# Deeper softmax ring and a longer transpose lag in the attention pipeline of the decoder layer

A Trainium2 kernel in raw Bass, reviewed for correctness before it was run.

## The reference

~~~python
import numpy as np
import jax
import jax.numpy as jnp
def _softmax(x, axis=-1):
    return jax.nn.softmax(x, axis=axis)
def _gelu(x):
    return jax.nn.gelu(x, approximate=True)
def _silu(x):
    return jax.nn.silu(x)
def _sigmoid(x):
    return jax.nn.sigmoid(x)
def _layernorm(x, axis=-1, eps=1e-05):
    m = jnp.mean(x, axis=axis, keepdims=True)
    v = jnp.var(x, axis=axis, keepdims=True)
    return (x - m) / jnp.sqrt(v + eps)
def _scatter_add(tgt, idx, src, axis=0):
    return tgt.at[idx].add(src)
def _segment_sum(src, seg, n):
    return jax.ops.segment_sum(src, seg, n)
kernel_name = 'mk_decoder_postln_d1_seqx_r8_d68129'
def setup_inputs(seed: int=0):
    np.random.seed(seed)
    _w = jnp.asarray
    def _rec_inputs():
        import jax
        import jax.numpy as jnp
        _rk = jax.random.key(seed)
        x = 7.22e-05 + 1 * jax.random.normal(jax.random.fold_in(_rk, 1), (4, 256, 256), jnp.float32)
        _lenS = 256 - jax.random.randint(jax.random.fold_in(_rk, 7), (4,), 0, max(1, 256 // 4) + 1, jnp.int32)
        _lenS2 = 256 - jax.random.randint(jax.random.fold_in(_rk, 8), (4,), 0, max(1, 256 // 4) + 1, jnp.int32)
        _ctx_1024P = jax.random.normal(jax.random.fold_in(_rk, 11), (4, 16, 128), jnp.float32)
        _ctx_1024c = jax.random.dirichlet(jax.random.fold_in(_rk, 511), 0.3 * jnp.ones((16,), jnp.float32), (4, 256))
        _ctx_1024t = jnp.einsum('bsk,bkd->bsd', _ctx_1024c, _ctx_1024P)
        _ctx_1024t = _ctx_1024t * jax.lax.rsqrt(jnp.mean(jnp.square(_ctx_1024t)) + 1e-12) * 0.953939
        ctx_1024 = 2.81802e-05 + 1.00001 * (_ctx_1024t + 0.3 * jax.random.normal(jax.random.fold_in(_rk, 611), (4, 256, 128), jnp.float32))
        return (x, ctx_1024)
    x, ctx_1024 = _rec_inputs()
    def _L0_attn_setup():
        import jax, jax.numpy as jnp
        import numpy as np
        B, T, C = (1, 512, 256)
        H, HK, D = (16, 4, 128)
        W = 128
        THETA = 10000.0
        def sine_table(features, length, max_timescale):
            fraction = jnp.arange(0, features, 2, dtype=jnp.float32) / features
            timescale = max_timescale ** fraction
            ang = jnp.arange(length, dtype=jnp.float32)[:, None] / timescale[None, :]
            ang = jnp.concatenate([ang, ang], axis=-1)
            return (jnp.sin(ang), jnp.cos(ang))
        def rotate_half(x):
            x1, x2 = jnp.split(x, 2, axis=-1)
            return jnp.concatenate([-x2, x1], axis=-1)
        def apply_rope(u, sin, cos):
            return u * cos[None, :, None, :] + rotate_half(u) * sin[None, :, None, :]
        key = jax.random.key(seed)
        ks = jax.random.split(key, 5)
        std = 0.02
        return {'x': jax.random.normal(ks[0], (B, T, C), jnp.float32), 'q_kernel': jax.random.normal(ks[1], (C, H * D), jnp.float32) * std, 'k_kernel': jax.random.normal(ks[2], (C, HK * D), jnp.float32) * std, 'v_kernel': jax.random.normal(ks[3], (C, HK * D), jnp.float32) * std, 'out_kernel': jax.random.normal(ks[4], (H * D, C), jnp.float32) * std}
    _L0_attn_all = _L0_attn_setup()
    _L0_attn_in = {k: v for k, v in _L0_attn_all.items() if k in ('q_kernel', 'k_kernel', 'v_kernel', 'out_kernel')}
    del _L0_attn_all
    def _L0_xattn_setup():
        import jax, jax.numpy as jnp
        import numpy as np
        key = jax.random.key(seed)
        ks = jax.random.split(key, 6)
        B, L, N, C, D = (8, 64, 256, 128, 128)
        return {'teacher_logits': jax.random.normal(ks[0], (B, L, N), dtype=jnp.float32), 'teacher_features': jax.random.normal(ks[1], (B, N, C), dtype=jnp.float32), 'Wq': jax.random.normal(ks[2], (D, C), dtype=jnp.float32) * (1.0 / np.sqrt(C)), 'bq': jnp.zeros((D,), dtype=jnp.float32), 'Wk': jax.random.normal(ks[3], (D, C), dtype=jnp.float32) * (1.0 / np.sqrt(C)), 'bk': jnp.zeros((D,), dtype=jnp.float32)}
    _L0_xattn_all = _L0_xattn_setup()
    _L0_xattn_in = {k: v for k, v in _L0_xattn_all.items() if k in ('Wq', 'bq', 'Wk', 'bk')}
    del _L0_xattn_all
    def _L0_ffn_setup():
        import jax, jax.numpy as jnp
        import numpy as np
        D_MODEL, D_FF, NS, NR, KR = (256, 176, 2, 16, 4)
        B, S = (4, 256)
        def _moe_forward(u, shared_w1, shared_b1, shared_w2, shared_b2, routed_w1, routed_b1, routed_w2, routed_b2, centroids, bias):
            b, s, d = u.shape
            flat = u.reshape(-1, d)
            T = flat.shape[0]
            h = jax.nn.relu(jnp.einsum('td,ndf->ntf', flat, shared_w1) + shared_b1[:, None, :])
            shared_out = jnp.einsum('ntf,nfd->td', h, shared_w2) + shared_b2.sum(0)
            out = flat + shared_out
            scores = jax.nn.sigmoid(flat @ centroids.T) + bias
            vals, idx = jax.lax.top_k(scores, KR)
            gating = jnp.zeros_like(scores).at[jnp.arange(T)[:, None], idx].set(vals)
            gating = gating / jnp.clip(gating.sum(-1, keepdims=True), 1e-08)
            def step(acc, ew):
                w1, b1, w2, b2, g = ew
                hj = jax.nn.relu(flat @ w1 + b1)
                yj = hj @ w2 + b2
                return (acc + yj * g[:, None], None)
            rout0 = jnp.zeros_like(flat)
            rout, _ = jax.lax.scan(step, rout0, (routed_w1, routed_b1, routed_w2, routed_b2, gating.T))
            return (out + rout).reshape(b, s, d)
        key = jax.random.key(seed)
        ks = jax.random.split(key, 10)
        s1 = 1.0 / np.sqrt(D_MODEL)
        s2 = 1.0 / np.sqrt(D_FF)
        return {'u': jax.random.normal(ks[0], (B, S, D_MODEL), dtype=jnp.float32), 'shared_w1': jax.random.normal(ks[1], (NS, D_MODEL, D_FF), dtype=jnp.float32) * s1, 'shared_b1': jnp.zeros((NS, D_FF), dtype=jnp.float32), 'shared_w2': jax.random.normal(ks[2], (NS, D_FF, D_MODEL), dtype=jnp.float32) * s2, 'shared_b2': jnp.zeros((NS, D_MODEL), dtype=jnp.float32), 'routed_w1': jax.random.normal(ks[3], (NR, D_MODEL, D_FF), dtype=jnp.float32) * s1, 'routed_b1': jnp.zeros((NR, D_FF), dtype=jnp.float32), 'routed_w2': jax.random.normal(ks[4], (NR, D_FF, D_MODEL), dtype=jnp.float32) * s2, 'routed_b2': jnp.zeros((NR, D_MODEL), dtype=jnp.float32), 'centroids': jax.random.normal(ks[5], (NR, D_MODEL), dtype=jnp.float32) * s1, 'bias': jnp.zeros((NR,), dtype=jnp.float32)}
    _L0_ffn_all = _L0_ffn_setup()
    _L0_ffn_in = {k: v for k, v in _L0_ffn_all.items() if k in ('shared_w1', 'shared_b1', 'shared_w2', 'shared_b2', 'routed_w1', 'routed_b1', 'routed_w2', 'routed_b2', 'centroids', 'bias')}
    del _L0_ffn_all
    return {'x': x, 'ctx_1024': ctx_1024, 'L0_attn_q_kernel': _L0_attn_in['q_kernel'], 'L0_attn_k_kernel': _L0_attn_in['k_kernel'], 'L0_attn_v_kernel': _L0_attn_in['v_kernel'], 'L0_attn_out_kernel': _L0_attn_in['out_kernel'], 'L0_xattn_Wq': _L0_xattn_in['Wq'], 'L0_xattn_bq': _L0_xattn_in['bq'], 'L0_xattn_Wk': _L0_xattn_in['Wk'], 'L0_xattn_bk': _L0_xattn_in['bk'], 'L0_ffn_shared_w1': _L0_ffn_in['shared_w1'], 'L0_ffn_shared_b1': _L0_ffn_in['shared_b1'], 'L0_ffn_shared_w2': _L0_ffn_in['shared_w2'], 'L0_ffn_shared_b2': _L0_ffn_in['shared_b2'], 'L0_ffn_routed_w1': _L0_ffn_in['routed_w1'], 'L0_ffn_routed_b1': _L0_ffn_in['routed_b1'], 'L0_ffn_routed_w2': _L0_ffn_in['routed_w2'], 'L0_ffn_routed_b2': _L0_ffn_in['routed_b2'], 'L0_ffn_centroids': _L0_ffn_in['centroids'], 'L0_ffn_bias': _L0_ffn_in['bias']}
def reference(x, ctx_1024, L0_attn_q_kernel, L0_attn_k_kernel, L0_attn_v_kernel, L0_attn_out_kernel, L0_xattn_Wq, L0_xattn_bq, L0_xattn_Wk, L0_xattn_bk, L0_ffn_shared_w1, L0_ffn_shared_b1, L0_ffn_shared_w2, L0_ffn_shared_b2, L0_ffn_routed_w1, L0_ffn_routed_b1, L0_ffn_routed_w2, L0_ffn_routed_b2, L0_ffn_centroids, L0_ffn_bias):
    import jax
    import jax.numpy as jnp
    def _L0_attn_ref(x, q_kernel, k_kernel, v_kernel, out_kernel):
        import jax, jax.numpy as jnp
        import numpy as np
        B, T, C = (1, 512, 256)
        H, HK, D = (16, 4, 128)
        W = 128
        THETA = 10000.0
        def sine_table(features, length, max_timescale):
            fraction = jnp.arange(0, features, 2, dtype=jnp.float32) / features
            timescale = max_timescale ** fraction
            ang = jnp.arange(length, dtype=jnp.float32)[:, None] / timescale[None, :]
            ang = jnp.concatenate([ang, ang], axis=-1)
            return (jnp.sin(ang), jnp.cos(ang))
        def rotate_half(x):
            x1, x2 = jnp.split(x, 2, axis=-1)
            return jnp.concatenate([-x2, x1], axis=-1)
        def apply_rope(u, sin, cos):
            return u * cos[None, :, None, :] + rotate_half(u) * sin[None, :, None, :]
        b, t, c = x.shape
        q = jnp.dot(x, q_kernel).reshape(b, t, H, D)
        k = jnp.dot(x, k_kernel).reshape(b, t, HK, D)
        v = jnp.dot(x, v_kernel).reshape(b, t, HK, D)
        sin, cos = sine_table(D, t, THETA)
        q = apply_rope(q, sin, cos)
        k = apply_rope(k, sin, cos)
        rep = H // HK
        k = jnp.repeat(k, rep, axis=2)
        v = jnp.repeat(v, rep, axis=2)
        nb = t // W
        qb = q.reshape(b, nb, W, H, D)
        kb = k.reshape(b, nb, W, H, D)
        vb = v.reshape(b, nb, W, H, D)
        pad = ((0, 0), (1, 0), (0, 0), (0, 0), (0, 0))
        kp = jnp.pad(kb, pad)
        vp = jnp.pad(vb, pad)
        kw = jnp.concatenate([kp[:, :-1], kp[:, 1:]], axis=2)
        vw = jnp.concatenate([vp[:, :-1], vp[:, 1:]], axis=2)
        scale = 1.0 / np.sqrt(D)
        scores = jnp.einsum('bnqhd,bnkhd->bnhqk', qb, kw).astype(jnp.float32) * scale
        p = jnp.arange(W)[:, None]
        j = jnp.arange(2 * W)[None, :]
        base = (j >= p) & (j <= p + W)
        blk = jnp.arange(nb)[:, None, None]
        mask = base[None] & ((blk > 0) | (j[None] >= W))
        scores = jnp.where(mask[None, :, None], scores, jnp.float32(-1e+30))
        probs = jax.nn.softmax(scores, axis=-1).astype(v.dtype)
        ob = jnp.einsum('bnhqk,bnkhd->bnqhd', probs, vw)
        out = ob.reshape(b, t, H * D)
        return jnp.dot(out, out_kernel)
    def _L0_xattn_ref(teacher_logits, teacher_features, Wq, bq, Wk, bk):
        import jax, jax.numpy as jnp
        import numpy as np
        query = jnp.einsum('bnc,dc->bnd', teacher_features, Wq) + bq
        key = jnp.einsum('bnc,dc->bnd', teacher_features, Wk) + bk
        energy = jnp.einsum('bnd,bmd->bnm', query, key)
        attention = jax.nn.softmax(energy, axis=-1)
        x_m = jnp.einsum('bln,bmn->blm', teacher_logits, attention)
        return x_m
    def _L0_ffn_ref(u, shared_w1, shared_b1, shared_w2, shared_b2, routed_w1, routed_b1, routed_w2, routed_b2, centroids, bias):
        import jax, jax.numpy as jnp
        import numpy as np
        D_MODEL, D_FF, NS, NR, KR = (256, 176, 2, 16, 4)
        B, S = (4, 256)
        def _moe_forward(u, shared_w1, shared_b1, shared_w2, shared_b2, routed_w1, routed_b1, routed_w2, routed_b2, centroids, bias):
            b, s, d = u.shape
            flat = u.reshape(-1, d)
            T = flat.shape[0]
            h = jax.nn.relu(jnp.einsum('td,ndf->ntf', flat, shared_w1) + shared_b1[:, None, :])
            shared_out = jnp.einsum('ntf,nfd->td', h, shared_w2) + shared_b2.sum(0)
            out = flat + shared_out
            scores = jax.nn.sigmoid(flat @ centroids.T) + bias
            vals, idx = jax.lax.top_k(scores, KR)
            gating = jnp.zeros_like(scores).at[jnp.arange(T)[:, None], idx].set(vals)
            gating = gating / jnp.clip(gating.sum(-1, keepdims=True), 1e-08)
            def step(acc, ew):
                w1, b1, w2, b2, g = ew
                hj = jax.nn.relu(flat @ w1 + b1)
                yj = hj @ w2 + b2
                return (acc + yj * g[:, None], None)
            rout0 = jnp.zeros_like(flat)
            rout, _ = jax.lax.scan(step, rout0, (routed_w1, routed_b1, routed_w2, routed_b2, gating.T))
            return (out + rout).reshape(b, s, d)
        return _moe_forward(u, shared_w1, shared_b1, shared_w2, shared_b2, routed_w1, routed_b1, routed_w2, routed_b2, centroids, bias)
    x = _layernorm(x + _L0_attn_ref(x, L0_attn_q_kernel, L0_attn_k_kernel, L0_attn_v_kernel, L0_attn_out_kernel), axis=-1)
    x = _layernorm(x + _L0_xattn_ref(x, ctx_1024, L0_xattn_Wq, L0_xattn_bq, L0_xattn_Wk, L0_xattn_bk), axis=-1)
    x = _layernorm(x + _L0_ffn_ref(x, L0_ffn_shared_w1, L0_ffn_shared_b1, L0_ffn_shared_w2, L0_ffn_shared_b2, L0_ffn_routed_w1, L0_ffn_routed_b1, L0_ffn_routed_w2, L0_ffn_routed_b2, L0_ffn_centroids, L0_ffn_bias), axis=-1)
    return x
_drawn_inputs = setup_inputs
def setup_inputs(seed=0):
    import zlib
    import numpy as np
    out = dict(_drawn_inputs(seed))
    spreads = {'L0_xattn_bq': (0.0, 0.1),
     'L0_xattn_bk': (0.0, 0.8),
     'L0_ffn_shared_b1': (0.0, 0.1),
     'L0_ffn_shared_b2': (0.0, 0.1),
     'L0_ffn_routed_b1': (0.0, 0.542),
     'L0_ffn_routed_b2': (0.0, 0.368),
     'L0_ffn_bias': (0.0, 0.1)}
    factors = {'L0_attn_q_kernel': 4.944, 'L0_attn_k_kernel': 5.504}
    for name, (base, spread) in spreads.items():
        noise = np.random.default_rng([zlib.crc32(name.encode()), seed]).standard_normal(out[name].shape)
        drawn = base * np.exp(spread * noise) if base else spread * noise
        out[name] = jnp.asarray(drawn.astype(out[name].dtype))
    for name, factor in factors.items():
        out[name] = (out[name] * factor).astype(out[name].dtype)
    return out
~~~

## The kernel before

This version passed the check below.

Parts that the change does not touch are left out, as marked.

~~~python
from contextlib import ExitStack
import numpy as np
import concourse.bass as bass
from concourse import mybir
F32 = mybir.dt.float32
F32R = mybir.dt.float32r
ALU = mybir.AluOpType
ACT = mybir.ActivationFunctionType
AX = mybir.AxisListType
P = 128
B, T, C = 4, 256, 256
KC = C // P
TT = T // P
NT = B * TT
H, HK, D = 16, 4, 128
G = H // HK
W = 128
SCALE = float(1.0 / np.sqrt(D))
MASKED = -1e30
CX = 128
NS, NR, KR, FF = 2, 16, 4, 176
NE = NS + NR
F = NE * FF
NC = -(-F // P)
LAST = F - (NC - 1) * P
GB = 16
EPS = 1e-5
THETA = 10000.0
N = B * T
HALF = 512
NEVER = -3e38
SLOTS = ["x0", "x1", "k0", "k1", "q0", "q1", "v0", "v1", "q2", "q3", "q4", "q5", "q6", "q7"]
NSLOT = len(SLOTS)
ROPES = [s for s in SLOTS if s[0] in "kq"]
NROPE = len(ROPES)
SPLITS = [s for s in SLOTS if s[0] in "xv"]
NSPLIT = len(SPLITS)
STEP_SLOTS = {0: ["q2"], 2: ["q3"], 4: ["q4"], 6: ["q5"], 8: ["q6"], 10: ["q7"]}
NEXT_SLOTS = {12: ["x0"], 13: ["x1"], 16: ["k0"], 17: ["k1"], 18: ["q0"], 19: ["q1"], 20: ["v0"], 21: ["v1"]}
STEPS = H + 6
AHEAD = 2
def due(i, lag):
    g, rest = divmod(i - lag, G)
    return g if rest == 0 and 0 <= g < HK else None
def slot_count(b, s):
    return NSLOT * b + SLOTS.index(s) + 1
def rope_count(b, s):
    return NROPE * b + ROPES.index(s) + 1
def split_count(b, s):
    return NSPLIT * b + SPLITS.index(s) + 1
def head_count(b, h):
    return H * b + h + 1 + AHEAD
def place(engine, name):
    return ORDER[engine].index(name) + 1
def pv_count(b, g, blk):
    return 2 * HK * b + 2 * g + blk + 2
def rope_tables():
    fraction = np.arange(0, D, 2, dtype=np.float32) / np.float32(D)
    timescale = np.float32(THETA) ** fraction
    angle = np.arange(T, dtype=np.float32)[:, None] / timescale[None, :]
    cos, sin = np.cos(angle).T, np.sin(angle).T
    cos_t = np.concatenate([cos, cos], 0)
    sin_t = np.concatenate([-sin, sin], 0)
    two = lambda a: np.ascontiguousarray(np.concatenate([a, a], 1), dtype=np.float32)
    return two(cos_t), two(sin_t)
def window_mask():
    p, j = np.arange(W)[:, None], np.arange(2 * W)[None, :]
    return np.where((j >= p) & (j <= p + W), np.float32(0), np.float32(MASKED)).astype(np.float32)
def decoder_layer(nc, x, ctx_in, wq, wk, wv, wo, xwq, xbq, xwk, xbk, sw1, sb1, sw2, sb2,
                  rw1, rb1, rw2, rb2, cent, gbias, cos_c, sin_c, mask_c, ident_c, out, gates_d):
    es = ExitStack()
    with es:
        def sb(name, shape, dt=F32, where=es):
            return where.enter_context(nc.sbuf_tensor(name, shape, dt))
        def sem(name):
            return es.enter_context(nc.semaphore(name))
        bank = [es.enter_context(nc.psum_tensor(f"bank{i}", [P, HALF], F32)) for i in range(8)]
        proj_bank, score_bank, prob_bank = bank[0:2], bank[2:4], bank[4:6]
        pv_bank, attn_bank = bank[6], bank[7]
        ident = sb("ident", [P, P])
        res = sb("res", [P, NT, C])
        ln_stats = sb("ln_stats", [P, NT, 6])
        ln_mv = sb("ln_mv", [P, NT, 2])
        ln_var = sb("ln_var", [P, NT])
        ln_std = sb("ln_std", [P, NT])
        ln_rstd = sb("ln_rstd", [P, NT])
        att = ExitStack()
        stage = sb("stage", [P, 4, 1024], F32, att)
        wq_hi = sb("wq_hi", [P, KC, H * D], F32R, att)
        wq_lo = sb("wq_lo", [P, KC, H * D], F32R, att)
        wk_hi = sb("wk_hi", [P, KC, HK * D], F32R, att)
        wk_lo = sb("wk_lo", [P, KC, HK * D], F32R, att)
        wv_hi = sb("wv_hi", [P, KC, HK * D], F32R, att)
        wv_lo = sb("wv_lo", [P, KC, HK * D], F32R, att)
        wo_hi = sb("wo_hi", [P, H, C], F32R, att)
        wo_lo = sb("wo_lo", [P, H, C], F32R, att)
        cos_t = sb("cos_t", [P, HALF], F32, att)
        sin_t = sb("sin_t", [P, HALF], F32, att)
        mask = sb("mask", [P, 2 * W], F32, att)
        xb = sb("xb", [P, TT, C], F32, att)
        xT_hi = sb("xT_hi", [P, KC, T], F32R, att)
        xT_lo = sb("xT_lo", [P, KC, T], F32R, att)
        keyT = sb("keyT", [P, HK, T], F32, att)
        queryT = sb("queryT", [P, 4, 2, T], F32, att)
        v_hi = sb("v_hi", [P, TT, HK * D], F32R, att)
        v_lo = sb("v_lo", [P, TT, HK * D], F32R, att)
        swapped = sb("swapped", [P, 2, HALF], F32, att)
        by_cos = sb("by_cos", [P, 2, HALF], F32, att)
        by_sin = sb("by_sin", [P, 2, HALF], F32, att)
        scores = sb("scores", [P, 2, 3 * W], F32, att)
        top = sb("top", [P, 2, 2], F32, att)
        ntop = sb("ntop", [P, 2, 2], F32, att)
        probs = sb("probs", [P, 2, 3 * W], F32, att)
        psums = sb("psums", [P, 2, 2], F32, att)
        rsums = sb("rsums", [P, 2, 2], F32, att)
        nprobs = sb("nprobs", [P, 2, 3 * W], F32, att)
        pT_hi = sb("pT_hi", [P, 2, 3, G, W], F32R, att)
        pT_lo = sb("pT_lo", [P, 2, 3, G, W], F32R, att)
        oT_hi = sb("oT_hi", [P, 2, HALF], F32R, att)
        oT_lo = sb("oT_lo", [P, 2, HALF], F32R, att)
        att.close()
        w1_raw = sb("w1_raw", [P, KC, F])
        w2_raw = sb("w2_raw", [P, NC, C])
        assert KC * F + NC * C <= 4096 + 2 * KC * (H + 2 * HK) * D
        ctx_sb = sb("ctx_sb", [P, NT, CX])
        xw = sb("xw", [P, 2, CX])
        xb_cols = sb("xb_cols", [P, 2])
        ctxT = sb("ctxT", [P, N])
        xwT = sb("xwT", [P, 2, D])
        xqT = sb("xqT", [P, N])
        xkT = sb("xkT", [P, N])
        e_ntop = sb("e_ntop", [P, B, 2])
        e_exp = sb("e_exp", [P, B, 2, T])
        e_sum = sb("e_sum", [P, B, 2])
        e_rsum = sb("e_rsum", [P, B, 2])
        attT = sb("attT", [P, B, KC, T])
        x1 = sb("x1", [P, NT, C])
        x1T = sb("x1T", [P, B, KC, T])
        x2 = sb("x2", [P, NT, C])
        x2T = sb("x2T", [P, KC, N])
        x2T_hi = sb("x2T_hi", [P, KC, N], F32R)
        x2T_lo = sb("x2T_lo", [P, KC, N], F32R)
        cent_sb = sb("cent_sb", [NR, C])
        centT = sb("centT", [P, KC, NR])
        gbias_sb = sb("gbias_sb", [P, NR])
        sig = sb("sig", [P, NT, NR])
        SC = NR + 4
# ... lines 148 to 175 left out
        scored, score_read, top_done = sem("scored"), sem("score_read"), sem("top_done")
        exp_done, rsum_done, norm_done = sem("exp_done"), sem("rsum_done"), sem("norm_done")
        turned, pT_hi_done, pT_done = sem("turned"), sem("pT_hi_done"), sem("pT_done")
        pv_done, oT_hi_done, oT_done = sem("pv_done"), sem("oT_hi_done"), sem("oT_done")
        attn_done, res_done = sem("attn_done"), sem("res_done")
# ... lines 181 to 200 left out
        PIECES = [(wk_v, wk_hi[:], wk_lo[:], KC), (wv_v, wv_hi[:], wv_lo[:], KC)]
# ... lines 202 to 204 left out
        K_PIECE, V_PIECE, Q_PIECE, O_PIECE = 0, 1, 2, 6
# ... lines 206 to 209 left out
        def _(sp):
            sp.dma_start(ident[:], ident_c).then_inc(ld_ident, 16)
            sp.dma_start(xb[:], x[0].rearrange("(t p) c -> p t c", p=P)).then_inc(ld_xb, 16)
            for n in range(4):
# ... lines 214 to 222 left out
            with sp.Fori(0, B - 1) as b:
                sp.wait_ge(projected, slot_count(b, "x1"))
                sp.dma_start(xb[:], x[bass.ds(b + 1, 1)].rearrange("a (t p) c -> p (a t) c", p=P)).then_inc(ld_xb, 16)
            sp.wait_ge(projected, slot_count(B - 1, "q7"))
# ... lines 227 to 234 left out
            SF = NS * FF
# ... lines 236 to 288 left out
        def _(e):
# ... lines 290 to 293 left out
            def slot(b, s):
                n, kind, j = SLOTS.index(s), s[0], int(s[1])
                o = proj_bank[n % 2]
                if not (isinstance(b, int) and b == 0 and n < 2):
                    e.wait_ge(emptied, slot_count(b, s) - 2)
                if kind == "x":
                    e.wait_ge(ld_xb, 16 * (b + 1))
                    for t in range(TT):
                        mm = nc.tensor.transpose(o[:, t * P:(t + 1) * P], xb[:, t, j * P:(j + 1) * P], ident[:])
                elif kind == "v":
                    e.wait_ge(w_lo, V_PIECE + 1)
                    for k in range(KC):
                        tok = slice(j * P, (j + 1) * P)
                        mm = three(o[:], xT_hi[:, k, tok], xT_lo[:, k, tok], wv_hi[:, k, :], wv_lo[:, k, :],
                                   k == 0, k == KC - 1)
                else:
                    wh, wl = (wk_hi, wk_lo) if kind == "k" else (wq_hi, wq_lo)
                    e.wait_ge(w_lo, K_PIECE + 1 if kind == "k" else Q_PIECE + j // 2 + 1)
                    e.wait_ge(emptied, slot_count(b, "x1"))
                    for a in range(2):
                        for k in range(KC):
                            f = slice((2 * j + a) * D, (2 * j + a + 1) * D)
                            mm = three(o[:, a * T:(a + 1) * T], wh[:, k, f], wl[:, k, f],
                                       xT_hi[:, k, :], xT_lo[:, k, :], k == 0, k == KC - 1)
                mm.then_inc(projected, 1)
            def score(b, h):
                s = h // 2
                e.wait_ge(rope_add, rope_count(b, f"q{s}"))
                e.wait_ge(score_read, head_count(b, h - 2))
                q = queryT[:, s % 4, h % 2, :]
                o = score_bank[h % 2]
                nc.tensor.matmul(o[:, 0:W], q[:, 0:W], keyT[:, h // G, 0:W], start=True, stop=True)
                nc.tensor.matmul(o[:, W:3 * W], q[:, W:2 * W], keyT[:, h // G, :],
                                 start=True, stop=True).then_inc(scored, 1)
            def turn(b, h):
                e.wait_ge(norm_done, head_count(b, h))
                e.wait_ge(pT_done, head_count(b, h - 2))
                for k in range(3):
                    mm = nc.tensor.transpose(prob_bank[h % 2][:, k * W:(k + 1) * W],
                                             nprobs[:, h % 2, k * W:(k + 1) * W], ident[:])
                mm.then_inc(turned, 1)
            def values(b, g, blk):
                if blk == 0:
                    e.wait_ge(pT_done, head_count(b, G * g + G - 1))
                    e.wait_ge(emptied, slot_count(b, "v1"))
                e.wait_ge(oT_done, pv_count(b, g, blk) - 1)
                f = slice(g * D, (g + 1) * D)
                kinds = [0] if blk == 0 else [1, 2]
                for kind in kinds:
                    t = 0 if kind < 2 else 1
                    mm = three(pv_bank[:], v_hi[:, t, f], v_lo[:, t, f],
                               pT_hi[:, g % 2, kind, :, :].rearrange("p a q -> p (a q)"),
                               pT_lo[:, g % 2, kind, :, :].rearrange("p a q -> p (a q)"),
                               kind == kinds[0], kind == kinds[-1])
                mm.then_inc(pv_done, 1)
            def project_out(b, g, blk):
                if g == 0 and blk == 0:
                    e.wait_ge(res_done, b + 1)
                e.wait_ge(w_lo, O_PIECE + g + 1)
                e.wait_ge(oT_done, pv_count(b, g, blk))
                for a in range(G):
                    q = slice(a * W, (a + 1) * W)
                    mm = three(attn_bank[:, blk * C:(blk + 1) * C], oT_hi[:, blk, q], oT_lo[:, blk, q],
                               wo_hi[:, G * g + a, :], wo_lo[:, G * g + a, :],
                               g == 0 and blk == 0 and a == 0, g == HK - 1 and a == G - 1,
                               skip_group_check=True)
                if g == HK - 1 and blk == 1:
                    mm.then_inc(attn_done, 1)
            def batch(b, more):
                for i in range(STEPS):
                    if i < H:
                        score(b, i)
                    for s in STEP_SLOTS.get(i, []):
                        slot(b, s)
                    if more:
                        for s in NEXT_SLOTS.get(i, []):
                            slot(b + 1, s)
                    if 2 <= i < H + 2:
                        turn(b, i - 2)
                    for blk in range(2):
                        if (g := due(i, 6 + blk)) is not None:
                            values(b, g, blk)
                    for blk in range(2):
                        if (g := due(i, 8 + blk)) is not None:
                            project_out(b, g, blk)
            e.wait_ge(ld_ident, 16)
            for s in SLOTS[:8]:
                slot(0, s)
            with e.Fori(0, B - 1) as b:
                batch(b, True)
            batch(B - 1, False)
            n = [0]
            def step(mm, name):
                assert ORDER["pe"][n[0]] == name, (ORDER["pe"][n[0]], name)
                n[0] += 1
                mm.then_inc(pe, 1)
            def after(engine, name):
                e.wait_ge({'act': act, 'dve': dve}[engine], place(engine, name))
            e.wait_ge(ld_ctx, 16 * 5)
            e.wait_ge(res_done, B + 1)
            for h in range(2):
                for t in range(4):
                    mm = nc.tensor.transpose(bank[2 + h][:, t * P:(t + 1) * P], ctx_sb[:, 4 * h + t, :], ident[:])
                step(mm, f"ctxT {h}")
            for a in range(2):
                mm = nc.tensor.transpose(bank[0][:, a * D:(a + 1) * D], xw[:, a, :], ident[:])
            step(mm, "xwT")
            after("act", "ctxT 0"), after("act", "xwT"), after("dve", "ctxT 1")
            for a in range(2):
                for h in range(2):
                    o = bank[[0, 1, 4, 5][2 * a + h]]
                    mm = nc.tensor.matmul(o[:], xwT[:, a, :], ctxT[:, h * HALF:(h + 1) * HALF], start=True, stop=True)
                    step(mm, f"xp {a} {h}")
            after("act", "xqT 1"), after("dve", "xkT 1")
            E_BANK = [2, 3, 0, 1]
# ... lines 409 to 414 left out
            for b in range(B):
                after("dve", f"e_norm {b}")
                o = bank[[4, 5, 6, 7][b]]
                for k in range(KC):
                    for t in range(TT):
                        mm = nc.tensor.transpose(o[:, k * T + t * P:k * T + (t + 1) * P],
                                                 e_exp[:, b, t, k * P:(k + 1) * P], ident[:])
                step(mm, f"attT {b}")
            for b in range(B):
                after("dve", f"x1 {2 * b + 1}")
                for k in range(KC):
                    for t in range(TT):
                        mm = nc.tensor.transpose(bank[b][:, k * T + t * P:k * T + (t + 1) * P],
                                                 x1[:, TT * b + t, k * P:(k + 1) * P], ident[:])
                step(mm, f"x1T {b}")
            for b in range(B):
# ... lines 431 to 438 left out
            for k in range(KC):
                nc.tensor.transpose(bank[0][:, k * NR:(k + 1) * NR],
                                    cent_sb[:, k * P:(k + 1) * P], ident[0:NR, 0:NR])
            mm = nc.tensor.transpose(bank[0][:, 64:64 + NC], b1_rows[:], ident[0:NC, 0:NC])
            step(mm, "smallT")
            after("act", "smallT")
            for b in range(B):
                after("dve", f"x2 {2 * b + 1}")
                for k in range(KC):
                    for t in range(TT):
                        mm = nc.tensor.transpose(bank[b][:, k * T + t * P:k * T + (t + 1) * P],
                                                 x2[:, TT * b + t, k * P:(k + 1) * P], ident[:])
                step(mm, f"x2T {b}")
            for b in range(B):
# ... lines 453 to 459 left out
            for t in range(NT):
                mm = nc.tensor.transpose(bank[5 + t // 4][0:NR, (t % 4) * P:(t % 4 + 1) * P], gates[:, t, :], ident[:])
            step(mm, "gatesT")
            z_bank = [[bank[0], bank[1]], [bank[2], bank[3]]]
# ... lines 464 to 502 left out
            for t in range(NT):
                if t == 0:
                    after("act", "yT 0"), after("dve", "yT 0")
                if t == 4:
                    after("act", "yT 1"), after("dve", "yT 1")
                for d in range(KC):
                    mm = nc.tensor.transpose(bank[t // 2][:, (t % 2) * C + d * P:(t % 2) * C + (d + 1) * P],
                                             yT[:, d, t * P:(t + 1) * P], ident[:])
                if t % 2:
                    step(mm, f"y {t // 2}")
        @block.scalar
        def _(e):
            def piece(n):
                e.wait_ge(ld_stage[n % 4], 16 * (n // 4 + 1))
                nc.scalar.copy(PIECES[n][1], stage_view(n)).then_inc(w_hi, 1)
            def slot(b, s):
                n, kind, j = SLOTS.index(s), s[0], int(s[1])
                o = proj_bank[n % 2]
                e.wait_ge(projected, slot_count(b, s))
                if kind == "x":
                    nc.scalar.copy(xT_hi[:, j, :], o[:, 0:T]).then_inc(split_hi, 1)
                elif kind == "v":
                    nc.scalar.copy(v_hi[:, j, :], o[:]).then_inc(split_hi, 1)
                else:
                    r = ROPES.index(s)
                    if not (isinstance(b, int) and b == 0 and r < 2):
                        e.wait_ge(rope_mul, rope_count(b, s) - 2)
                    half = D // 2
                    nc.scalar.copy(swapped[0:half, r % 2, :], o[half:D, :])
                    nc.scalar.copy(swapped[half:D, r % 2, :], o[0:half, :]).then_inc(swap_done, 1)
            def softmax_exp(b, h):
                u = h % 2
                e.wait_ge(top_done, head_count(b, h))
                e.wait_ge(norm_done, head_count(b, h - 2))
                nc.scalar.activation(probs[:, u, 0:W], scores[:, u, 0:W], ACT.Exp, bias=ntop[:, u, 0:1],
                                     scale=SCALE, accum_out=psums[:, u, 0:1])
                nc.scalar.activation(probs[:, u, W:3 * W], scores[:, u, W:3 * W], ACT.Exp, bias=ntop[:, u, 1:2],
                                     scale=SCALE, accum_out=psums[:, u, 1:2]).then_inc(exp_done, 1)
            def probs_hi(b, h):
                e.wait_ge(turned, head_count(b, h))
                nc.scalar.copy(pT_hi[:, (h // G) % 2, :, h % G, :],
                               prob_bank[h % 2][:, 0:3 * W].rearrange("p (k q) -> p k q", k=3)).then_inc(pT_hi_done, 1)
            def heads_hi(b, g, blk):
                e.wait_ge(pv_done, pv_count(b, g, blk))
                nc.scalar.copy(oT_hi[:, blk, :], pv_bank[:]).then_inc(oT_hi_done, 1)
            def batch(b, more):
                for i in range(STEPS):
                    if i < H:
                        softmax_exp(b, i)
                    for s in STEP_SLOTS.get(i, []):
                        slot(b, s)
                    if more:
                        for s in NEXT_SLOTS.get(i, []):
                            slot(b + 1, s)
                    if 2 <= i < H + 2:
                        probs_hi(b, i - 2)
                    for blk in range(2):
                        if (g := due(i, 6 + blk)) is not None:
                            heads_hi(b, g, blk)
            e.sem_inc(exp_done, AHEAD)
            e.sem_inc(pT_hi_done, AHEAD)
            e.sem_inc(oT_hi_done, 1)
            e.sem_inc(pv_done, 1)
            slot(0, "x0"), slot(0, "x1")
            piece(0)
            piece(1)
            piece(2)
            for s in SLOTS[2:8]:
                slot(0, s)
            for m in range(3, len(PIECES)):
                piece(m)
            with e.Fori(0, B - 1) as b:
                batch(b, True)
            batch(B - 1, False)
            n = [0]
            def step(ins, name):
                assert ORDER["act"][n[0]] == name, (ORDER["act"][n[0]], name)
                n[0] += 1
                ins.then_inc(act, 1)
            def after(name):
                e.wait_ge(pe, place("pe", name))
            def after_dve(name):
                e.wait_ge(dve, place("dve", name))
            after("ctxT 0")
            step(nc.scalar.copy(ctxT[:, 0:HALF], bank[2][:]), "ctxT 0")
            after("xwT")
            step(nc.scalar.copy(xwT[:].rearrange("p a d -> p (a d)"), bank[0][:, 0:2 * D]), "xwT")
            for h in range(2):
                after(f"xp 0 {h}")
                step(nc.scalar.activation(xqT[:, h * HALF:(h + 1) * HALF], bank[h][:], ACT.Identity,
                                          bias=xb_cols[:, 0:1]), f"xqT {h}")
            for b in range(B):
                after_dve(f"e_top {b}")
                for t in range(TT):
                    ins = nc.scalar.activation(e_exp[:, b, t, :], bank[[2, 3, 0, 1][b]][:, t * T:(t + 1) * T], ACT.Exp,
                                               bias=e_ntop[:, b, t:t + 1], accum_out=e_sum[:, b, t:t + 1])
                step(ins, f"e_exp {b}")
            for b in range(B):
# ... lines 601 to 621 left out
            def relu(c, par, h, n=P):
                e.wait_ge(z_done, 2 * c + h + 1)
                e.sem_inc(act_passed, 1)
                nc.scalar.activation(hid[0:n, par, h * HALF:(h + 1) * HALF], bank[2 * par + h][0:n, :], ACT.Relu,
                                     bias=b1_cols[0:n, bass.ds(c, 1)]).then_inc(relu_done, 1)
            def hid_high(c, par, h, n=P):
                e.wait_ge(gated, 2 * c + h + 1)
                cols = slice(h * HALF, (h + 1) * HALF)
                nc.scalar.copy(hid_hi[0:n, par, cols], hid[0:n, par, cols]).then_inc(hid_hi_done, 1)
            def high_parts(c, par, nxt=None, n=P, n_next=P):
                relu(c, par, 0, n), relu(c, par, 1, n)
                if nxt is not None:
                    split_w1(nxt, 1 - par, n_next)
                hid_high(c, par, 0, n), hid_high(c, par, 1, n)
                if nxt is not None:
                    e.wait_ge(y_done, nxt - 1)
                    split_w2(nxt, 1 - par, n_next)
# ... lines 639 to 655 left out
        def _(e):
# ... lines 657 to 660 left out
            def slot(b, s):
                n, kind, j = SLOTS.index(s), s[0], int(s[1])
                o = proj_bank[n % 2]
                if kind in "xv":
                    e.wait_ge(split_hi, split_count(b, s))
                    if kind == "x":
                        low(xT_lo[:, j, :], o[:, 0:T], xT_hi[:, j, :]).then_inc(emptied, 1)
                    else:
                        low(v_lo[:, j, :], o[:], v_hi[:, j, :]).then_inc(emptied, 1)
                    return
                r = ROPES.index(s)
                e.wait_ge(swap_done, rope_count(b, s))
                if not (isinstance(b, int) and b == 0 and r < 2):
                    e.wait_ge(rope_add, rope_count(b, s) - 2)
                nc.vector.tensor_tensor(by_cos[:, r % 2, :], o[:], cos_t[:], ALU.mult).then_inc(emptied, 1)
                nc.vector.tensor_tensor(by_sin[:, r % 2, :], swapped[:, r % 2, :], sin_t[:], ALU.mult).then_inc(rope_mul, 1)
            def mask_and_top(b, h):
                u = h % 2
                e.wait_ge(scored, H * b + h + 1)
                e.wait_ge(exp_done, head_count(b, h - 2))
                e.sem_inc(dve_passed, 1)
                o = score_bank[u]
                nc.vector.tensor_tensor_reduce(scores[:, u, 0:W], o[:, 0:W], mask[:, W:2 * W], 1.0, NEVER,
                                               ALU.add, ALU.max, top[:, u, 0:1])
                nc.vector.tensor_tensor_reduce(scores[:, u, W:3 * W], o[:, W:3 * W], mask[:], 1.0, NEVER,
                                               ALU.add, ALU.max, top[:, u, 1:2]).then_inc(score_read, 1)
                e.wait_ge(score_read, head_count(b, h))
                nc.vector.tensor_scalar(ntop[:, u, :], top[:, u, :], -SCALE, None, ALU.mult).then_inc(top_done, 1)
            def recip(b, h):
                e.wait_ge(exp_done, head_count(b, h))
                nc.vector.reciprocal(rsums[:, h % 2, :], psums[:, h % 2, :]).then_inc(rsum_done, 1)
            def probs_lo(b, h):
                e.wait_ge(pT_hi_done, head_count(b, h))
                g = (h // G) % 2
                low(pT_lo[:, g, :, h % G, :], prob_bank[h % 2][:, 0:3 * W].rearrange("p (k q) -> p k q", k=3),
                    pT_hi[:, g, :, h % G, :]).then_inc(pT_done, 1)
            def heads_lo(b, g, blk):
                e.wait_ge(oT_hi_done, pv_count(b, g, blk))
                low(oT_lo[:, blk, :], pv_bank[:], oT_hi[:, blk, :]).then_inc(oT_done, 1)
            def residual(b):
                e.wait_ge(attn_done, b + 1)
                r = res[:, bass.ds(b * TT, TT), :]
                nc.vector.tensor_tensor(r, attn_bank[:].rearrange("p (t c) -> p t c", t=TT), r, ALU.add).then_inc(res_done, 1)
            def batch(b, more):
                for i in range(STEPS):
                    if i < H:
                        mask_and_top(b, i)
                    if 1 <= i < H + 1:
                        recip(b, i - 1)
                    for s in STEP_SLOTS.get(i, []):
                        slot(b, s)
                    if more:
                        for s in NEXT_SLOTS.get(i, []):
                            slot(b + 1, s)
                    if 2 <= i < H + 2:
                        probs_lo(b, i - 2)
                    for blk in range(2):
                        if (g := due(i, 6 + blk)) is not None:
                            heads_lo(b, g, blk)
                residual(b)
            for s in (score_read, top_done, rsum_done, pT_done):
                e.sem_inc(s, AHEAD)
            for s in (oT_done, res_done):
                e.sem_inc(s, 1)
            slot(0, "x0"), slot(0, "x1")
            piece(0)
            piece(1)
            piece(2)
            e.wait_ge(ld_tables, 48)
            for s in SLOTS[2:8]:
                slot(0, s)
            for m in range(3, len(PIECES)):
                piece(m)
            e.wait_ge(ld_res, 16)
            with e.Fori(0, B - 1) as b:
                batch(b, True)
            batch(B - 1, False)
            n = [0]
            def step(ins, name):
                assert ORDER["dve"][n[0]] == name, (ORDER["dve"][n[0]], name)
                n[0] += 1
                ins.then_inc(dve, 1)
            def after(name):
                e.wait_ge(pe, place("pe", name))
            def after_act(name):
                e.wait_ge(act, place("act", name))
            def settle():
                e.wait_ge(dve, n[0])
            def ln_sums(src, which, tiles, tag):
# ... lines 750 to 756 left out
                step(nc.vector.tensor_scalar(ln_var[:, a:z], ln_mv[:, a:z, 1:2].rearrange("p t a -> p (t a)"),
                                             EPS, None, ALU.add), f"var {tag}")
            def ln_apply(dst, src, which, tiles, tag):
                after_act(f"std {tag}")
                a, z = tiles[0], tiles[-1] + 1
                step(nc.vector.reciprocal(ln_rstd[:, a:z], ln_std[:, a:z]), f"rstd {tag}")
                settle()
                for t in tiles:
# ... lines 765 to 771 left out
            for h in range(2):
                after(f"xp 1 {h}")
                step(nc.vector.tensor_scalar(xkT[:, h * HALF:(h + 1) * HALF], bank[4 + h][:], xb_cols[:, 1:2], None,
                                             ALU.add), f"xkT {h}")
            for b in range(B):
# ... lines 777 to 779 left out
            for b in range(B):
                after_act(f"e_exp {b}")
                step(nc.vector.reciprocal(e_rsum[:, b, :], e_sum[:, b, :]), f"e_rsum {b}")
                settle()
                for t in range(TT):
                    ins = nc.vector.tensor_scalar(e_exp[:, b, t, :], e_exp[:, b, t, :], e_rsum[:, b, t:t + 1], None, ALU.mult)
                step(ins, f"e_norm {b}")
            ln_apply(x1, res, 1, range(NT), "1")
            for b in range(B):
                after(f"xm {b}")
                tiles = slice(TT * b, TT * (b + 1))
                step(nc.vector.tensor_tensor(res[:, tiles, :], bank[4 + b][:].rearrange("p (t c) -> p t c", t=TT),
                                             x1[:, tiles, :], ALU.add), f"xres {b}")
            nc.vector.memset(choice[:, :, NR:SC], NEVER)
            step(nc.vector.memset(gatesT[:], 1.0), "gates ready")
# ... lines 795 to 823 left out
            settle()
            step(nc.vector.tensor_scalar(gate_sum[:], gate_sum[:], 1e-8, None, ALU.max), "gate clip")
            settle()
            step(nc.vector.reciprocal(gate_rsum[:], gate_sum[:]), "gate rsum")
            settle()
            step(nc.vector.tensor_tensor(gates[:], gates[:], gate_rsum[:].rearrange("p (t a) -> p t a", a=1).broadcast_to((P, NT, NR)),
# ... lines 830 to 852 left out
            low_parts(NC - 2, 1)
            low_parts(NC - 1, 0, LAST)
            e.wait_ge(y_done, NC)
            for h in range(2):
                step(nc.vector.tensor_copy(yT[:, 1, h * HALF:(h + 1) * HALF], bank[6 + h][:]), f"yT {h}")
            for q in range(2):
                tiles = range(4 * q, 4 * q + 4)
                for u in range(2 * q, 2 * q + 2):
                    after(f"y {u}")
                    pair = slice(2 * u, 2 * u + 2)
                    step(nc.vector.scalar_tensor_tensor(res[:, pair, :], x2[:, pair, :], 2.0,
                                                        bank[u][:].rearrange("p (t c) -> p t c", t=2),
                                                        ALU.mult, ALU.add), f"yres {u}")
                settle()
                ln_sums(res, 3, tiles, f"3 {q}")
            for q in range(2):
                ln_apply(x3, res, 3, range(4 * q, 4 * q + 4), f"3 {q}")
        @block.gpsimd
        def _(e):
            def slot(b, s):
                if s[0] not in "kq":
                    return
                r, j = ROPES.index(s), int(s[1])
                o = keyT[:, 2 * j:2 * j + 2, :] if s[0] == "k" else queryT[:, j % 4, :, :]
                e.wait_ge(rope_mul, rope_count(b, s))
                nc.gpsimd.tensor_tensor(o.rearrange("p a t -> p (a t)"), by_cos[:, r % 2, :], by_sin[:, r % 2, :],
                                        ALU.add).then_inc(rope_add, 1)
            def normalise(b, h):
                u = h % 2
                e.wait_ge(rsum_done, head_count(b, h))
                e.wait_ge(turned, head_count(b, h - 2))
                e.sem_inc(pool_passed, 1)
                nc.gpsimd.tensor_scalar(nprobs[:, u, 0:W], probs[:, u, 0:W], rsums[:, u, 0:1], 1.0, ALU.mult, ALU.mult)
                nc.gpsimd.tensor_scalar(nprobs[:, u, W:3 * W], probs[:, u, W:3 * W], rsums[:, u, 1:2], 1.0,
                                        ALU.mult, ALU.mult).then_inc(norm_done, 1)
            def batch(b, more):
                for i in range(STEPS):
                    if 1 <= i < H + 1:
                        normalise(b, i - 1)
                    for s in STEP_SLOTS.get(i, []):
                        slot(b, s)
                    if more:
                        for s in NEXT_SLOTS.get(i, []):
                            slot(b + 1, s)
            e.sem_inc(norm_done, AHEAD)
            e.sem_inc(turned, AHEAD)
            for s in SLOTS[2:8]:
                slot(0, s)
            with e.Fori(0, B - 1) as b:
                batch(b, True)
            batch(B - 1, False)
            def low_w1(c, par, n=P):
                e.wait_ge(w1_hi_done, c + 1)
                nc.gpsimd.tensor_tensor(w1_lo[:, par, :, 0:n], w1_raw[:, :, bass.ds(c * P, n)],
                                        w1_hi[:, par, :, 0:n].bitcast(F32), ALU.subtract).then_inc(w1_done, 1)
            def low_w2(c, par, n=P):
                e.wait_ge(w2_hi_done, c + 1)
                nc.gpsimd.tensor_tensor(w2_lo[0:n, par, :], w2_raw[0:n, bass.ds(c, 1), :].rearrange("p a c -> p (a c)"),
                                        w2_hi[0:n, par, :].bitcast(F32), ALU.subtract).then_inc(w2_done, 1)
# ... lines 912 to 919 left out
ORDER = {
# ... lines 921 to 927 left out
    + [f"e_top {b}" for b in range(B)] + [f"{w} {b}" for b in range(B) for w in ("e_rsum", "e_norm")]
    + ["rstd 1"] + [f"x1 {t}" for t in range(NT)] + [f"xres {b}" for b in range(B)] + ["gates ready"]
    + [f"{w} 2 {t}" for w in ("stats", "aggr") for t in range(NT)] + ["var 2", "rstd 2"] + [f"x2 {t}" for t in range(NT)]
    + ["x2T_hi 0", "x2T_hi 1", "x2T_lo", "choice", "best", "best four", "taken", "chosen", "open", "gate sum", "gate clip", "gate rsum",
# ... lines 932 to 935 left out
_INS = ["x", "ctx_1024", "L0_attn_q_kernel", "L0_attn_k_kernel", "L0_attn_v_kernel", "L0_attn_out_kernel",
# ... lines 937 to 939 left out
def kernel(**inputs):
# ... lines 941 to 946 left out
    for name, a in [(n, inputs[n]) for n in _INS] + list(consts.items()):
        a = np.ascontiguousarray(a)
        arrays[f"in_{name}"] = a
        args.append(nc.dram_tensor(f"in_{name}", a.shape, mybir.dt.from_np(a.dtype), kind="ExternalInput").ap())
    out = nc.dram_tensor("out", (B, T, C), F32, kind="ExternalOutput").ap()
    gates_d = nc.dram_tensor("gates_d", (NE * FF // GB, N), F32, kind="Internal").ap()
# ... lines 953 to 956 left out
~~~

## The change

The change gives each head more slack between its exponentials and its probability transpose. `probs`, `psums`, `rsums` and `nprobs` become rings of `RING = 4` heads instead of two, and the transposes, value matmuls and output projections all run one step later through `LAG = 3`. The batch grows to 23 steps, and the next batch's value projections move to steps 21 and 22 so that they still follow the last value matmuls. The arithmetic is meant to stay the same, with less waiting between PE, ScalarE, VectorE and GpSimd.

~~~diff
--- before.py
+++ after.py
@@ -35,11 +35,13 @@
 NROPE = len(ROPES)
 SPLITS = [s for s in SLOTS if s[0] in "xv"]
 NSPLIT = len(SPLITS)
 STEP_SLOTS = {0: ["q2"], 2: ["q3"], 4: ["q4"], 6: ["q5"], 8: ["q6"], 10: ["q7"]}
-NEXT_SLOTS = {12: ["x0"], 13: ["x1"], 16: ["k0"], 17: ["k1"], 18: ["q0"], 19: ["q1"], 20: ["v0"], 21: ["v1"]}
-STEPS = H + 6
-AHEAD = 2
+NEXT_SLOTS = {12: ["x0"], 13: ["x1"], 16: ["k0"], 17: ["k1"], 18: ["q0"], 19: ["q1"], 21: ["v0"], 22: ["v1"]}
+LAG = 3
+STEPS = H + LAG + 4
+RING = 4
+AHEAD = RING
 def due(i, lag):
     g, rest = divmod(i - lag, G)
     return g if rest == 0 and 0 <= g < HK else None
 def slot_count(b, s):
@@ -109,12 +111,12 @@
         by_sin = sb("by_sin", [P, 2, HALF], F32, att)
         scores = sb("scores", [P, 2, 3 * W], F32, att)
         top = sb("top", [P, 2, 2], F32, att)
         ntop = sb("ntop", [P, 2, 2], F32, att)
-        probs = sb("probs", [P, 2, 3 * W], F32, att)
-        psums = sb("psums", [P, 2, 2], F32, att)
-        rsums = sb("rsums", [P, 2, 2], F32, att)
-        nprobs = sb("nprobs", [P, 2, 3 * W], F32, att)
+        probs = sb("probs", [P, RING, 3 * W], F32, att)
+        psums = sb("psums", [P, RING, 2], F32, att)
+        rsums = sb("rsums", [P, RING, 2], F32, att)
+        nprobs = sb("nprobs", [P, RING, 3 * W], F32, att)
         pT_hi = sb("pT_hi", [P, 2, 3, G, W], F32R, att)
         pT_lo = sb("pT_lo", [P, 2, 3, G, W], F32R, att)
         oT_hi = sb("oT_hi", [P, 2, HALF], F32R, att)
         oT_lo = sb("oT_lo", [P, 2, HALF], F32R, att)
@@ -329,9 +331,9 @@
                 e.wait_ge(norm_done, head_count(b, h))
                 e.wait_ge(pT_done, head_count(b, h - 2))
                 for k in range(3):
                     mm = nc.tensor.transpose(prob_bank[h % 2][:, k * W:(k + 1) * W],
-                                             nprobs[:, h % 2, k * W:(k + 1) * W], ident[:])
+                                             nprobs[:, h % RING, k * W:(k + 1) * W], ident[:])
                 mm.then_inc(turned, 1)
             def values(b, g, blk):
                 if blk == 0:
                     e.wait_ge(pT_done, head_count(b, G * g + G - 1))
@@ -367,15 +369,15 @@
                         slot(b, s)
                     if more:
                         for s in NEXT_SLOTS.get(i, []):
                             slot(b + 1, s)
-                    if 2 <= i < H + 2:
-                        turn(b, i - 2)
+                    if LAG <= i < H + LAG:
+                        turn(b, i - LAG)
                     for blk in range(2):
-                        if (g := due(i, 6 + blk)) is not None:
+                        if (g := due(i, LAG + 4 + blk)) is not None:
                             values(b, g, blk)
                     for blk in range(2):
-                        if (g := due(i, 8 + blk)) is not None:
+                        if (g := due(i, LAG + 6 + blk)) is not None:
                             project_out(b, g, blk)
             e.wait_ge(ld_ident, 16)
             for s in SLOTS[:8]:
                 slot(0, s)
@@ -530,15 +532,15 @@
                     half = D // 2
                     nc.scalar.copy(swapped[0:half, r % 2, :], o[half:D, :])
                     nc.scalar.copy(swapped[half:D, r % 2, :], o[0:half, :]).then_inc(swap_done, 1)
             def softmax_exp(b, h):
-                u = h % 2
+                u, w = h % 2, h % RING
                 e.wait_ge(top_done, head_count(b, h))
-                e.wait_ge(norm_done, head_count(b, h - 2))
-                nc.scalar.activation(probs[:, u, 0:W], scores[:, u, 0:W], ACT.Exp, bias=ntop[:, u, 0:1],
-                                     scale=SCALE, accum_out=psums[:, u, 0:1])
-                nc.scalar.activation(probs[:, u, W:3 * W], scores[:, u, W:3 * W], ACT.Exp, bias=ntop[:, u, 1:2],
-                                     scale=SCALE, accum_out=psums[:, u, 1:2]).then_inc(exp_done, 1)
+                e.wait_ge(norm_done, head_count(b, h - RING))
+                nc.scalar.activation(probs[:, w, 0:W], scores[:, u, 0:W], ACT.Exp, bias=ntop[:, u, 0:1],
+                                     scale=SCALE, accum_out=psums[:, w, 0:1])
+                nc.scalar.activation(probs[:, w, W:3 * W], scores[:, u, W:3 * W], ACT.Exp, bias=ntop[:, u, 1:2],
+                                     scale=SCALE, accum_out=psums[:, w, 1:2]).then_inc(exp_done, 1)
             def probs_hi(b, h):
                 e.wait_ge(turned, head_count(b, h))
                 nc.scalar.copy(pT_hi[:, (h // G) % 2, :, h % G, :],
                                prob_bank[h % 2][:, 0:3 * W].rearrange("p (k q) -> p k q", k=3)).then_inc(pT_hi_done, 1)
@@ -553,12 +555,12 @@
                         slot(b, s)
                     if more:
                         for s in NEXT_SLOTS.get(i, []):
                             slot(b + 1, s)
-                    if 2 <= i < H + 2:
-                        probs_hi(b, i - 2)
+                    if LAG <= i < H + LAG:
+                        probs_hi(b, i - LAG)
                     for blk in range(2):
-                        if (g := due(i, 6 + blk)) is not None:
+                        if (g := due(i, LAG + 4 + blk)) is not None:
                             heads_hi(b, g, blk)
             e.sem_inc(exp_done, AHEAD)
             e.sem_inc(pT_hi_done, AHEAD)
             e.sem_inc(oT_hi_done, 1)
@@ -687,9 +689,9 @@
                 e.wait_ge(score_read, head_count(b, h))
                 nc.vector.tensor_scalar(ntop[:, u, :], top[:, u, :], -SCALE, None, ALU.mult).then_inc(top_done, 1)
             def recip(b, h):
                 e.wait_ge(exp_done, head_count(b, h))
-                nc.vector.reciprocal(rsums[:, h % 2, :], psums[:, h % 2, :]).then_inc(rsum_done, 1)
+                nc.vector.reciprocal(rsums[:, h % RING, :], psums[:, h % RING, :]).then_inc(rsum_done, 1)
             def probs_lo(b, h):
                 e.wait_ge(pT_hi_done, head_count(b, h))
                 g = (h // G) % 2
                 low(pT_lo[:, g, :, h % G, :], prob_bank[h % 2][:, 0:3 * W].rearrange("p (k q) -> p k q", k=3),
@@ -711,12 +713,12 @@
                         slot(b, s)
                     if more:
                         for s in NEXT_SLOTS.get(i, []):
                             slot(b + 1, s)
-                    if 2 <= i < H + 2:
-                        probs_lo(b, i - 2)
+                    if LAG <= i < H + LAG:
+                        probs_lo(b, i - LAG)
                     for blk in range(2):
-                        if (g := due(i, 6 + blk)) is not None:
+                        if (g := due(i, LAG + 4 + blk)) is not None:
                             heads_lo(b, g, blk)
                 residual(b)
             for s in (score_read, top_done, rsum_done, pT_done):
                 e.sem_inc(s, AHEAD)
@@ -877,11 +879,11 @@
                 e.wait_ge(rope_mul, rope_count(b, s))
                 nc.gpsimd.tensor_tensor(o.rearrange("p a t -> p (a t)"), by_cos[:, r % 2, :], by_sin[:, r % 2, :],
                                         ALU.add).then_inc(rope_add, 1)
             def normalise(b, h):
-                u = h % 2
+                u = h % RING
                 e.wait_ge(rsum_done, head_count(b, h))
-                e.wait_ge(turned, head_count(b, h - 2))
+                e.wait_ge(turned, head_count(b, h - RING))
                 e.sem_inc(pool_passed, 1)
                 nc.gpsimd.tensor_scalar(nprobs[:, u, 0:W], probs[:, u, 0:W], rsums[:, u, 0:1], 1.0, ALU.mult, ALU.mult)
                 nc.gpsimd.tensor_scalar(nprobs[:, u, W:3 * W], probs[:, u, W:3 * W], rsums[:, u, 1:2], 1.0,
                                         ALU.mult, ALU.mult).then_inc(norm_done, 1)
~~~

## The check

The check is the build for the chip, then a run in the instruction-level simulator with its race detector on. The run must end, and the outputs must be finite and agree with the reference within bounds. The ways it can end:

A. it passes
B. a data race: two accesses to the same memory (SBUF, PSUM or DRAM) that nothing orders, a PSUM bank conflict among them
C. a semaphore race: a wait that different increments can meet, or an increment or clear that is not ordered with a wait and can change what the wait sees
D. deadlock or hang: instructions wait on each other for ever, whether the build finds the cycle, the simulator stops, or the run times out
E. NaN or inf turns up in an output or on the way
F. wrong values: finite, but they differ from the reference by more than the check allows
G. a read of memory that was never written or still holds another tile's data, or an access out of bounds
H. the build refuses the kernel: no space, an operand or instruction that the hardware rules do not allow, or a check of the builder such as low-precision accumulation
I. the chip stops the program with an error

## The review, before the run

**Semaphore offsets.** `head_count` now adds `AHEAD = 4`, and every semaphore it is used with is preset through `AHEAD`:
- ScalarE presets `exp_done` and `pT_hi_done`.
- VectorE presets `score_read`, `top_done`, `rsum_done` and `pT_done`.
- GpSimd presets `norm_done` and `turned`.

Waits that stay two heads back become `h + 3` in batch 0. Heads 0 and 1 ask for 3 and 4, which the preset meets, and head 2 asks for 5, the first real increment. Waits four heads back become `h + 1`, so head 4 asks for 5. `scored` has no preset, and its wait is the plain `H * b + h + 1`.

`turned` has two incrementers. PE's first increment follows `norm_done` of head 0, which follows GpSimd's preset, so the order is fixed.

**Ring buffers.** All users index by `h % RING`, and H = 16 is a multiple of 4, so slots line up across batches.
- `probs`: exp(h) waits `norm_done` of h-4, the last reader.
- `psums`: the reader recip(h-4) precedes normalise(h-4) through `rsum_done`, so the same wait covers it.
- `rsums`: recip(h) waits `exp_done` of h, which already followed normalise(h-4).
- `nprobs`: normalise(h) waits `turned` of h-4.

**Buffers still two deep.** `scores` and `ntop` keep `u = h % 2`, and `mask_and_top` still waits `exp_done` of h-2. `score_bank` keeps `score_read` of h-2. `prob_bank` keeps `pT_done` of h-2, which follows the ScalarE read through `pT_hi_done`. None of these relied on the shorter ring.

**Orders that come only from PE program order.**
- `pT_hi`/`pT_lo` hold two groups. values(g,1) is at step 4g+8 and turn(4(g+2)) at step 4g+11, so `turned` covers the reuse.
- `oT_hi`/`oT_lo`: project_out(g-1,blk) is at 4g+5+blk and values(g,blk) at 4g+7+blk, so `pv_done` covers it.
- `v_hi`/`v_lo`: values(3,1) moves to step 20. Slots run before values within a step, so v0 left at step 20 would have raced. The new `21: ["v0"], 22: ["v1"]` keeps it safe.
- - `keyT`, `queryT` and `xT` keep at least their old step distances.

**Step range.** The last project_out is due at i = 12 + 10 = 22, and `STEPS` is 23, so it is issued and `attn_done` fires once per batch. PE, ScalarE and VectorE share the same lags. GpSimd's normalise range is unchanged.

**Deadlock.** Each wait points to an earlier step, or to an earlier stage of the same step. For example, turn(i-3) needs norm(i-3) from GpSimd step i-2, exp(i) needs norm(i-4), and values at 4g+7 needs probs_lo at 4g+6. The slot v1 at step 22 needs q1 emptied (step 19). `residual` waits on PE step 22, whose operands were finished by step 20. No cycle was found.

**PSUM.** `pv_bank` is guarded by `oT_done` and `attn_bank` by `res_done`. The start flag is still on the first output projection in the bank.

**Space.** The attention phase grows by 6,176 bytes per partition. Summing the allocations gives about 190,560 bytes plus 9,056 of permanent tensors, so 199,616. The Trainium skill's SBUF page gives about 208 KiB (212,992) usable on trn2, so this fits. It would not fit in 192 KiB.

**Overlay.** `w1_raw`, `w2_raw`, `ctx_sb`, `xw` and `xb_cols` lie over `stage` and the projection weights, which come before the enlarged arrays and do not move. Later compute writes follow `e.wait_ge(res_done, B + 1)` on PE or on VectorE. Some later SP loads are not shown; the small tensors visible here already overlaid live attention buffers before the change.

**Numerics.** The operations and their order within a head are the same. Each slice of `nprobs` is written in full before its transpose.

The place that deserves the least trust is the memory growth, together with the overlay loads that are not shown.

A 91%, B 3%, C 1%, D 2%, E 0.5%, F 1%, G 0.5%, H 1%, I 0%.
Forecast: A

## The result

The version passed the check.

## Which parts matter

Each of these was run through the same check:

- the change without its part at lines 113 to 333 (from `probs = sb("probs", [P, 2, 3 * W], F32, att)`) of the kernel before: was refused by the build ("IndexError: index 2 for dimension 1 is out of range [0, 2) for [128, 2, 384]. Note bass does not support negative indexing. /   line 515, in decoder_layer: @block.scalar /   line 577, in _: batch(b, True)")
- the change without its part at lines 534 to 560 (from `u = h % 2`) of the kernel before: read memory that it had not written, or went out of bounds ("RuntimeError: Attempt to read data for sbuf tensor psums (id: 39) accessed memory that's uninitialized")
- the change without its part at lines 691 to 691 (from `nc.vector.reciprocal(rsums[:, h % 2, :], psums[:, h % 2, :]).then_inc(`) of the kernel before: failed with a data race ("RaceCondition: Single-core race (core 0) / WRITE(rsums) without proper synchronization with prior op READ(rsums) which is Pool instruction #12, but this WRITE is only synchronized with Pool instructions through #9. / Prior Instruction I-3207 :  PL TensorScalarPtr out=[dt.float32@nprobs_set:[[1536, 128], [1, 128]]] in=[dt.float32@probs_set:[[1536, 128], [1, 128]], dt.float32@rsums_set:[[8, 128], [1, 1]], 1] op0=AluOpType.mult reverse0=False op1=AluOpType.mult reverse1=False apply_transpose=False is_tensor_scalar_addr=False is_scalar_tensor_tensor=False is")

## Why

The change holds because every user of the four widened arrays moved to `h % RING` together, and each reuse is ordered, directly or through a chain of waits, after the last reader four heads back.

**Ring of four.** `probs` and `psums` are written by `softmax_exp`, which waits `e.wait_ge(norm_done, head_count(b, h - RING))`. Normalising head h-4 is the last read of that `probs` slot. It also follows `rsum_done` of h-4, so the `psums` slot has been read too. `nprobs` is guarded by `e.wait_ge(turned, head_count(b, h - RING))`.

`rsums` has no direct wait on its reader. `recip(h)` waits `exp_done` of h, and that exponential already followed the normalisation of h-4. This reaches back four heads.

The runs with a part left out bear this out:
- With `recip` left at `h % 2`, its write for head 2 lands in the slot that `normalise` of head 0 reads, while the chain of waits reaches only to head -2. The run reported "WRITE(rsums) without proper synchronization with prior op READ(rsums)".
- With the ScalarE part left out, exponentials fill only `psums` slots 0 and 1, and `recip` of head 2 reads slot 2. The run reported an uninitialised read of `psums`.
- With the allocations and the `turn` index left out, index 2 does not fit a dimension of 2, and the build refused it.

**Buffers still two deep.** `scores` and `ntop` keep `u = h % 2`. Their guard, `exp_done` of h-2 in `mask_and_top`, waits for their own reader and does not depend on the normalisation. `prob_bank` keeps its wait on `pT_done` of h-2.

**Offsets.** `head_count` adds `AHEAD`, now 4, and the presets of `exp_done`, `pT_hi_done`, `score_read`, `top_done`, `rsum_done`, `pT_done`, `norm_done` and `turned` all use the same `AHEAD`. In batch 0 a wait two heads back asks for h + 3. Heads 0 and 1 are met by the preset, and head 2 needs the first real increment. A wait four heads back asks for h + 1, so head 4 is the first to need a real one.

**Value tiles.** `values(3, 1)` now runs at step 12 + 3 + 5 = 20. Slots come before values within a step, so the old `20: ["v0"]` would have let ScalarE overwrite `v_hi` with nothing ordering it after that read (not run). At step 21 the write is safe: ScalarE has passed `heads_hi(3, 1)`, which waits `pv_done`, in step 20. VectorE writes `v_lo` only after `split_hi`.

**Step count.** The last `project_out` falls at 12 + 3 + 6 + 1 = 22, and `STEPS = H + LAG + 4` gives steps 0 to 22. With 22 steps PE would never issue it. VectorE's `residual(b)`, which comes after its own step loop, would then wait for an `attn_done` that never comes (not run).

**Transposed probabilities.** Group g is last read at step 4g + 8 and its slot is next filled at 4g + 11, the same distance as before. PE, ScalarE and VectorE share the new lags.

**Space.** The growth is 6,176 bytes per partition, and the build accepted it.

**Not settled.** No run isolates the move of `v0` and `v1`, the step count, `AHEAD`, or the lag on one engine alone. The left-out ScalarE part mixed its index, its wait and its lag, so the lag's own weight is unknown. That later loads do not collide with the attention arrays that moved rests on the pass, since part of those loads is in lines left out.

## On a chip

The pass does not show that the longer lag and deeper ring save any time on a chip; nothing shown measures that. Orders that rest partly on PE issue order, such as value matmuls before later transposes, agree with the Trainium skill's page on TensorE, which says that matmuls start and complete in program order, but no chip run is shown.

## The review in hindsight

The forecast was right. What decided it was the walk over the ring buffers, above all "recip(h) waits `exp_done` of h, which already followed normalise(h-4)". The run that left `recip` at two slots failed on exactly that pair, the `rsums` write against the GpSimd read. The check that "All users index by `h % RING`" matches the run without the ScalarE part; the build refused the remaining one because the arrays themselves were left two deep.

The review also spotted that v0 left at step 20 would have raced, and counted the last output projection against `STEPS`.

One heading is too strong: "Orders that come only from PE program order." For `v_hi` and `pT_hi` there is a semaphore as well, because ScalarE passes `heads_hi`, with its wait on `pv_done`, before it overwrites them. This does not alter the verdict. The place named as least trusted, memory growth together with the overlay loads that are not shown, did not fail this check.

## What to carry to other kernels

When a ring is deepened, change the allocation, every writer's and reader's index, and that ring's reuse waits together, and keep the waits of buffers that stay at the old depth: in the runs above, a part left out gave a build error, an uninitialised read or a race. For each array, ask how many heads back its chain of waits really reaches, mainly where the guard is indirect, as for `rsums`: a slot count smaller than that reach is a race.
